# A change to a kernel

A Trainium2 kernel in Tile. Each change is traced through the code before it is run; then its result is given, and at the end why.

## The inputs

The reference program's inputs, by name, type and shape:

~~~text
L0_attn_x: float32 [32, 256, 128]
L0_attn_norm_gamma: float32 [128]
L0_attn_norm_beta: float32 [128]
L0_attn_in_w: float32 [128, 768]
L0_attn_in_b: float32 [768]
L0_attn_conv_w: float32 [256, 1, 3]
L0_attn_conv_b: float32 [256]
L0_attn_A_log: float32 [256, 64]
L0_attn_B_p: float32 [256, 64]
L0_attn_C_p: float32 [256, 64]
L0_attn_D_p: float32 [256]
L0_attn_out_w: float32 [256, 128]
L0_attn_out_b: float32 [128]
L0_ffn_gate_w: float32 [16, 128]
L0_ffn_Wg: float32 [16, 256, 128]
L0_ffn_Wu: float32 [16, 256, 128]
L0_ffn_Wd: float32 [16, 128, 256]
L0_ffn_Ws_g: float32 [256, 128]
L0_ffn_Ws_u: float32 [256, 128]
L0_ffn_Ws_d: float32 [128, 256]
L1_attn_qkv_w: float32 [128, 384]
L1_attn_qkv_b: float32 [384]
L1_attn_gate_w: float32 [128, 128]
L1_attn_gate_b: float32 [128]
L1_attn_ln_g: float32 [128]
L1_attn_ln_b: float32 [128]
L1_ffn_gate_w: float32 [128, 8]
L1_ffn_gate_b: float32 [8]
L1_ffn_w1: float32 [8, 128, 512]
L1_ffn_b1: float32 [8, 512]
L1_ffn_w2: float32 [8, 512, 128]
L1_ffn_b2: float32 [8, 128]
L1_ffn_ws1: float32 [128, 512]
L1_ffn_bs1: float32 [512]
L1_ffn_ws2: float32 [512, 128]
L1_ffn_bs2: float32 [128]
L2_attn_W_dq: float32 [128, 32]
L2_attn_W_uq: float32 [32, 128]
L2_attn_W_dkv: float32 [128, 32]
L2_attn_W_uk: float32 [32, 128]
L2_attn_W_uv: float32 [32, 128]
L2_attn_W_o: float32 [128, 128]
L2_ffn_base_W: float32 [128, 128]
L2_ffn_base_b: float32 [128]
L2_ffn_shared_A: float32 [16, 128]
L2_ffn_shared_B: float32 [128, 16]
L2_ffn_routed_A: float32 [6, 16, 128]
L2_ffn_routed_B: float32 [6, 128, 16]
L2_ffn_router_W: float32 [6, 128]
L2_ffn_router_b: float32 [6]
L3_attn_W_in: float32 [128, 128]
L3_attn_b_in: float32 [128]
L3_attn_W_out: float32 [128, 128]
L3_attn_b_out: float32 [128]
L3_attn_decay: float32 []
L3_attn_mix: float32 []
L3_ffn_in_proj_w: float32 [384, 128]
L3_ffn_in_proj_b: float32 [384]
L3_ffn_out_proj_w: float32 [128, 128]
L3_ffn_out_proj_b: float32 [128]
L3_ffn_ln1_g: float32 [128]
L3_ffn_ln1_b: float32 [128]
L3_ffn_ln2_g: float32 [128]
L3_ffn_ln2_b: float32 [128]
L3_ffn_w_group: float32 [128, 4]
L3_ffn_b_group: float32 [4]
L3_ffn_w_expert: float32 [4, 128, 2]
L3_ffn_b_expert: float32 [4, 2]
L3_ffn_w1: float32 [8, 128, 256]
L3_ffn_b1: float32 [8, 256]
L3_ffn_w2: float32 [8, 256, 128]
L3_ffn_b2: float32 [8, 128]
~~~

## The kernel

This version passes the check below. Parts that the changes do not touch are left out, as marked.

~~~python
import itertools
from contextlib import ExitStack
import numpy as np
import concourse.bass as bass
import concourse.tile as tile
from concourse import mybir
from concourse.masks import make_identity
F32 = mybir.dt.float32
BF16 = mybir.dt.bfloat16
F32R = mybir.dt.float32r
AF = mybir.ActivationFunctionType
ALU = mybir.AluOpType
# ... lines 13 to 16 left out
NB, SEQ, D = 32, 256, 128
NT = NB * SEQ // P
# ... lines 19 to 155 left out
        self.nc.vector.tensor_scalar(m, m, count - 0.5, None, ALU.is_lt)
        return m
    def to_channels(self, dst, pp, wk, stats, affine=None):
        nc = self.nc
        for blk in range(NBLK):
            xn = wk.tile([P, 4, D], F32, name="xn")
            for i in range(4):
                self.normed(xn[:, i, :], 4 * blk + i, *stats)
            t = pp.tile([P, 512], F32, name="t")
            self.transpose4(t, xn)
            if affine is None:
                nc.scalar.copy(dst[:, blk, :], t)
            else:
                nc.scalar.activation(
                    dst[:, blk, :], t, AF.Identity, bias=affine[1], scale=affine[0]
                )
class Norm:
    def __init__(self, K, pool, tag, double):
        self.nc, self.n = K.nc, 2 if double else 1
        self.st = pool.tile([P, NT, 6], F32, name=f"st_{tag}")
        self.mean, self.dif, self.m2 = (
            pool.tile([P, NT], F32, name=f"{n}_{tag}") for n in ("mean", "dif", "m2")
        )
        self.v, self.t, self.u, self.root = (
            pool.tile([P, self.n, NT], F32, name=f"{n}_{tag}") for n in ("v", "t", "u", "r")
        )
        self.r = self.root[:, 0, :]
        if double:
            self.r2 = self.root[:, 1, :]
    def take(self, src, lo, hi):
        for j in range(lo, hi):
            self.nc.vector.bn_stats(self.st[:, j, :], src[:, j, :])
    def close(self, lo, hi):
        for _ in self.steps(lo, hi):
            pass
    def steps(self, lo, hi):
        nc = self.nc
        st = self.st[:, lo:hi, :]
        mean, dif, m2 = (a[:, lo:hi] for a in (self.mean, self.dif, self.m2))
        v, t, u, r = (a[:, :, lo:hi] for a in (self.v, self.t, self.u, self.root))
        nc.vector.tensor_add(mean, st[:, :, 1], st[:, :, 4])
        yield
        nc.vector.tensor_scalar_mul(mean, mean, 0.5)
        yield
        nc.vector.tensor_sub(dif, st[:, :, 1], st[:, :, 4])
        yield
        nc.vector.tensor_mul(dif, dif, dif)
        yield
        nc.vector.tensor_add(m2, st[:, :, 2], st[:, :, 5])
        yield
        nc.vector.scalar_tensor_tensor(m2, dif, D / 4.0, m2, ALU.mult, ALU.add)
        yield
        nc.vector.tensor_scalar(v[:, 0], m2, 1.0 / D, LN_EPS, ALU.mult, ALU.add)
        yield
        if self.n == 2:
            nc.vector.tensor_scalar(
                v[:, 1], m2, (1.0 + LN_EPS) / D, LN_EPS**2, ALU.mult, ALU.add
            )
            yield
        ri, ti, vi = (a.bitcast(mybir.dt.int32) for a in (r, t, v))
        nc.vector.tensor_scalar(ti, vi, 1, None, ALU.logical_shift_right)
        yield
        nc.vector.tensor_scalar(ri, ti, -1.0, float(0x5F3759DF), ALU.mult, ALU.add)
        yield
        nc.vector.tensor_mul(t, r, r)
        yield
        nc.vector.tensor_mul(t, t, v)
        yield
        nc.vector.tensor_scalar(u, t, 0.375, -1.25, ALU.mult, ALU.add)
        yield
        nc.vector.tensor_mul(u, u, t)
        yield
        nc.vector.scalar_tensor_tensor(r, u, 1.875, r, ALU.add, ALU.mult)
        yield
        nc.vector.tensor_mul(t, r, r)
        yield
        nc.vector.tensor_mul(t, t, v)
        yield
        nc.vector.tensor_scalar(t, t, -0.5, 1.5, ALU.mult, ALU.add)
        yield
# ... lines 236 to 242 stand in the diff
        self.groups = ranks * NT * P // self.GROUP + self.NE
        self.count = self.NE * self.ROOM
        dram = K.pool(es, tag + "slots", 1, DRAM)
        self.rows = dram.tile([self.count, self.WIDE], F32, name=f"{tag}_rows")
        self.back = dram.tile([self.count + ranks * NT * P, D], F32, name=f"{tag}_back")
    def fill(self, pool):
        nc = self.K.nc
        n = 6
        blank = [pool.tile([P, n, self.WIDE], F32, name=f"blank{i}") for i in range(2)]
        for t in blank:
            nc.gpsimd.memset(t, 0.0)
        rows = self.rows.rearrange("(c p n) w -> c p n w", p=P, n=n)
        for i in range(self.count // P // n):
            t = blank[i % 2]
            nc.gpsimd.iota(
                t[:, :, D], pattern=[[1, n]], base=i * n * P, channel_multiplier=n,
                allow_small_or_imprecise_dtypes=True,
            )
            nc.gpsimd.dma_start(rows[i], t)
    def begin(self, pool, most):
        nc = self.K.nc
        self.every = pool.tile([P, P], BF16, name="every")
        self.first = pool.tile([P, P], BF16, name="first")
        nc.gpsimd.memset(self.every, 1.0)
        nc.gpsimd.affine_select(
            out=self.first, in_=self.every, pattern=[[1, P]], compare_op=ALU.is_gt, fill=0.0,
            base=0, channel_multiplier=-1,
        )
        self.go_on = pool.tile([P, self.NE, most], F32, name="go_on")
        nc.gpsimd.memset(self.go_on, 1.0)
        nc.gpsimd.memset(self.go_on[:, :, 0:1], 0.0)
        self.seen = pool.tile([P, self.NE], F32, name="seen")
        self.floor = pool.tile([P, self.NE], F32, name="floor")
        for t in (self.seen, self.floor):
            nc.gpsimd.iota(
                t, pattern=[[self.ROOM, self.NE]], base=0, channel_multiplier=0,
                allow_small_or_imprecise_dtypes=True,
            )
        n = NT * P // self.GROUP
        self.steps = pool.tile([P, n], F32, name="steps")
        nc.gpsimd.iota(
            self.steps, pattern=[[self.GROUP, n]], base=0, channel_multiplier=0,
            allow_small_or_imprecise_dtypes=True,
        )
        self.number = pool.tile([1, self.groups], F32, name="number")
        nc.gpsimd.iota(
# ... lines 289 to 294 stand in the diff
            channel_multiplier=1, allow_small_or_imprecise_dtypes=True,
        )
    def places(self, pool, bank, picks, out):
        NE = self.NE
        nc = self.K.nc
        n, most = picks[0].shape[1], self.go_on.shape[2]
        def new(name, dtype=F32):
            return pool.tile([P, NE * most], dtype, name=name)[:, 0 : NE * n]
        taken = new("taken", BF16).rearrange("p (e n) -> p e n", e=NE)
        turned = [m.rearrange("p n e -> p e n") for m in picks]
        if len(picks) == 1:
            nc.vector.tensor_copy(taken, turned[0])
        else:
            nc.vector.tensor_add(taken, *turned)
        yield
        yield "PE"
        t = bank()
        before, total = (
            (t[:, i, 0 : NE * n] if len(t.shape) == 3 else t[:, i * NE * n : (i + 1) * NE * n])
            .rearrange("p (e n) -> p e n", e=NE)
            for i in range(2)
        )
        nc.tensor.matmul(before, self.first, taken, start=True, stop=True)
        nc.tensor.matmul(total, self.every, taken, start=True, stop=True)
        sums = new("sums").rearrange("p (e n) -> p e n", e=NE)
        if n == most:
            nc.vector.tensor_tensor_scan(
                sums.rearrange("p e n -> p (e n)"), self.go_on.rearrange("p e n -> p (e n)"),
                total.rearrange("p e n -> p (e n)"), 0.0, ALU.mult, ALU.add,
            )
        else:
            for e in range(NE):
                nc.vector.tensor_tensor_scan(
                    sums[:, e, :], self.go_on[:, e, 0:n], total[:, e, :], 0.0, ALU.mult, ALU.add
                )
        slot = new("slot").rearrange("p (e n) -> p e n", e=NE)
        nc.vector.tensor_sub(slot, sums, total)
        nc.vector.tensor_add(slot, slot, before)
        yield
        nc.vector.tensor_add(slot, slot, self.seen.unsqueeze(2).to_broadcast([P, NE, n]))
        nc.vector.tensor_add(self.seen, self.seen, sums[:, :, n - 1])
        yield
        for m, u in zip(picks, out):
            mine = new("mine").rearrange("p (n e) -> p n e", e=NE)
            s = pool.tile([P, most], F32, name="place")[:, 0:n]
            nc.vector.tensor_mul(mine, m, slot.rearrange("p e n -> p n e"))
            yield
            nc.vector.tensor_reduce(s, mine, axis=AX.X, op=ALU.add)
            yield
            nc.vector.tensor_copy(u, s)
            yield
    def finish(self, pool, long, expert, start):
        NE, G, n = self.NE, self.GROUP, self.groups
        nc = self.K.nc
        most = NT * P // G
        count = pool.tile([P, NE], F32, name="count")
        nc.vector.tensor_sub(count, self.seen, self.floor)
        over = pool.tile([P, NE, most], F32, name="over")
        nc.vector.tensor_tensor(
            over, count.unsqueeze(2).to_broadcast([P, NE, most]),
            self.steps.unsqueeze(1).to_broadcast([P, NE, most]), ALU.is_gt,
        )
        need = pool.tile([P, NE], F32, name="need")
        nc.vector.tensor_reduce(need, over, axis=AX.X, op=ALU.add)
        end = pool.tile([P, NE], F32, name="end")
        nc.vector.tensor_tensor_scan(end, self.every[:, 0:NE], need, 0.0, ALU.mult, ALU.add)
        past = pool.tile([1, n, NE - 1], F32, name="past")
        nc.vector.tensor_tensor(
            past, self.number.unsqueeze(2).to_broadcast([1, n, NE - 1]),
            end[0:1, 0 : NE - 1].unsqueeze(1).to_broadcast([1, n, NE - 1]), ALU.is_ge,
        )
        which = pool.tile([1, n], F32, name="which")
        nc.vector.tensor_reduce(which, past, axis=AX.X, op=ALU.add)
        nc.vector.tensor_scalar(expert, which, float(long), None, ALU.mult)
        nc.vector.tensor_mul(
            past, past, need[0:1, 0 : NE - 1].unsqueeze(1).to_broadcast([1, n, NE - 1])
        )
        mine = pool.tile([1, n], F32, name="mine_of")
        nc.vector.tensor_reduce(mine, past, axis=AX.X, op=ALU.add)
        nc.vector.tensor_sub(mine, self.number, mine)
# ... lines 375 to 378 left out
        self.K.tc.declare_no_dep(ins, group=key, reason="rows that differ")
        self.K.tc.add_to_no_dep_group(key, ins)
    def send(self, slot, row):
        i = self.K.nc.gpsimd.indirect_dma_start(
            self.rows, bass.IndirectOffsetOnAxis(ap=slot, axis=0), row, None
        )
        self.free(self.tag + "send", i.ins)
    def result(self, place, row):
        i = self.K.nc.gpsimd.indirect_dma_start(
            self.back, bass.IndirectOffsetOnAxis(ap=place, axis=0), row, None
        )
        self.free(self.tag + "result", i.ins)
    def experts(self, w_all, expert, start, F, act):
        K, tag = self.K, self.tag
        nc = K.nc
        N, FC = self.GROUP // P, F // P
# ... lines 395 to 397 left out
        with ExitStack() as ps:
# ... lines 399 to 404 left out
            def fetch(g):
                at = nc.sync.value_load(
                    start[0:1, g : g + 1], min_val=0, max_val=self.count - self.GROUP
                )
                xs = gp.tile([P, N, self.WIDE], F32, name="xs")
                nc.sync.dma_start(
                    xs, self.rows[bass.ds(at, self.GROUP)].rearrange("(n p) w -> p n w", p=P)
# ... lines 412 to 472 left out
def l0_attn(K):
# ... lines 474 to 476 left out
    with ExitStack() as es:
# ... lines 478 to 512 left out
        for n in range(3):
            for row, t in ((0, 0), (2, SEQ - 1)):
                nc.gpsimd.affine_select(
                    out=valid, in_=valid, pattern=[[1, SEQ]], compare_op=ALU.not_equal, fill=0.0,
                    base=-(4 * n + row) * SEQ - t, channel_multiplier=SEQ,
# ... lines 518 to 605 left out
        py = K.pool(es, "a0py", 2, PSUM)
# ... lines 607 to 755 left out
    NE, CAP, F = 16, 32, 256
# ... lines 757 to 1001 left out
                        nc.scalar.activation(h[:, c, :], g, AF.Gelu)
                        nc.vector.tensor_mul(h[:, c, :], h[:, c, :], u)
                    if late:
                        lower(*late)
                    late = (e, hb, h)
                    if hb == 0 and e + 2 < NE:
                        experts.append(expert(e + 2))
            lower(*late)
        norm = K.next_norm()
        with ExitStack() as ps:
            bw = K.pool(ps, "f0b", 3)
            pt = K.pool(ps, "f0bt", 3, PSUM)
            po = K.pool(ps, "f0bo", 3, PSUM)
            def turn(b):
                t = pt.tile([P, 4, D], F32, name="t")
                put = bw.tile([P, 4, SEQ], F32, name="put")
                for g in range(4):
                    nc.tensor.transpose(
                        t[:, g, :], xs[:, g, b].rearrange("p a s -> p (a s)"), K.ident
                    )
                at, score = (tab[:, b // 8, k, b % 8, :] for k in range(2))
                nc.vector.tensor_tensor(
                    put, pos.unsqueeze(1).to_broadcast([P, 4, SEQ]),
                    at.unsqueeze(2).to_broadcast([P, 4, SEQ]), ALU.is_equal,
                )
                eo = bw.tile([P, 4, D], F32, name="eo")
                for g in range(4):
                    nc.scalar.activation(eo[:, g, :], t[:, g, :], AF.Copy, scale=score[:, g : g + 1])
                return put, eo
            def give(b, put, eo):
                o = po.tile([P, 2, D], F32, name="o")
                for h in range(2):
                    for g in range(4):
                        nc.tensor.matmul(
                            o[:, h, :], put[:, g, h * P : (h + 1) * P], eo[:, g, :],
                            start=g == 0, stop=g == 3,
                        )
                xb = K.x[:, 2 * b : 2 * b + 2, :]
                nc.vector.tensor_add(xb, xb, o)
            def sums(b):
                norm.take(K.x, 2 * b, 2 * b + 2)
                if b % 16 == 15:
                    norm.close(2 * b - 30, 2 * b + 2)
            late = []
            for b in range(NB + 2):
                if b < NB:
                    late.append((b, *turn(b)))
                if 0 < b <= NB:
                    give(*late.pop(0))
                if b > 1:
                    sums(b - 2)
def layer1(K):
    nc, ins = K.nc, K.ins
    NE, F = 8, 512
    FC, CHUNK = F // P, 16
    LONG = 2 * F + FC + D
    S = K.slots1
    before, after = K.norm_of_x, K.next_norm()
    def numbers(w, e, eng):
        eng.dma_start(w[:, 0:F], ins["f1_w1"][e])
        eng.dma_start(
            w[:, F : 2 * F].rearrange("p (c d) -> p c d", c=FC),
            ins["f1_w2"][e].rearrange("(c p) d -> p c d", p=P),
        )
        eng.dma_start(w[:, 2 * F : 2 * F + FC], ins["f1_b1"][:, e * FC : (e + 1) * FC])
    with ExitStack() as es:
        sp = K.pool(es, "l1", 1)
        xnT = sp.tile([P, NBLK, 512], F32, name="xnT")
        row = sp.tile([P, NT, S.WIDE], F32, name="row")
        weight = sp.tile([P, NT], F32, name="weight")
        nmr = sp.tile([P, NT], F32, name="nmr")
        expert = sp.tile([1, S.groups], mybir.dt.int32, name="expert")
        start = sp.tile([1, S.groups], mybir.dt.int32, name="start")
        b2 = sp.tile([3, NE + 1, D], BF16, name="b2")
        w = K.load(sp, "a1_w")
        wq, wkk, wv, wg = (w[:, i * D : (i + 1) * D] for i in range(4))
        cols = K.load(sp, "a1_cols")
        bq, bk, bg, gamma, beta = (cols[:, i : i + 1] for i in range(5))
        gate_w = K.load(sp, "f1_gate_w")
        gate_b = K.load_bcast(sp, "f1_gate_b", NE)
# ... lines 1082 to 1087 stand in the diff
            allow_small_or_imprecise_dtypes=True,
        )
        with ExitStack() as bs:
            bp = K.pool(bs, "l1b", 1)
            K.second_biases(bp, b2, "f1_b2")
            bv = sp.tile([3, D], BF16, name="bv")
            nc.vector.tensor_copy(
                bv, K.split(bp, K.load_rows(bp, "a1_bv"), K.parts(bp, 3), "bv")
            )
        three = S.every[0:3, :]
        tri = K.causal(sp)
        mask = sp.tile([P, 3, P], F32, name="mask")
        nc.gpsimd.memset(mask, 1.0)
        nc.gpsimd.tensor_copy(mask[:, 0, :], tri)
        nc.gpsimd.tensor_copy(mask[:, 2, :], tri)
        nbq = sp.tile([P, 1], F32, name="nbq")
        nc.vector.tensor_scalar_mul(nbq, bq, -1.0)
        rw = K.pool(es, "l1r", 1)
        lw = K.pool(es, "l1l", 2)
        active, ready, turned, logits, hold = [], [], [], {}, {}
        def settle(lo):
            hi = lo + CHUNK
            for _ in after.steps(lo, hi):
                yield
            nc.vector.scalar_tensor_tensor(
                nmr[:, lo:hi], after.mean[:, lo:hi], -1.0, after.r[:, lo:hi], ALU.mult, ALU.mult
            )
            yield
            for j in range(lo, hi):
                nc.scalar.activation(
                    row[:, j, 0:D], K.x[:, j, :], AF.Identity, bias=nmr[:, j : j + 1],
                    scale=after.r[:, j : j + 1],
                )
                if j % 4 == 3:
                    ready.append(j // 4)
                yield
        def gate(pt, pl):
            count = [g for g in active if hold.get(g[1])][:1]
            new = ready.pop(0) if ready else None
            old = turned.pop() if turned else None
            if new is not None:
                t = pt.tile([P, 512], F32, name="t")
                K.transpose4(t, row[:, 4 * new : 4 * new + 4, 0:D])
            if count or old is not None:
                u = pl.tile([P, 512], F32, name="u")
            if old is not None:
                out = u[:, 0 : 4 * NE].rearrange("p (n e) -> p n e", n=4)
                for i in range(4):
                    nc.tensor.matmul(
                        out[:, i, :], xnT[:, old, i * P : (i + 1) * P], gate_w, start=True,
                        stop=True,
                    )
            if new is not None:
                nc.scalar.copy(xnT[:, new, :], t)
                turned.append(new)
            if old is not None:
                lo, at = 4 * old // CHUNK * CHUNK, 4 * old % CHUNK
                if at == 0:
                    logits[lo] = lw.tile([P, CHUNK, NE], F32, name="lg")
                nc.vector.tensor_add(
                    logits[lo][:, at : at + 4, :], out,
                    gate_b.unsqueeze(1).to_broadcast([P, 4, NE]),
                )
                if at == CHUNK - 4:
                    active.append((choose(lo), lo))
            for g in count:
                hold[g[1]] = u[:, 256:512]
                go(g)
        def choose(lo):
            n, hi = CHUNK, lo + CHUNK
            lg = logits.pop(lo)
            def new(name, *shape):
                return rw.tile([P, n, *shape], F32, name=name)
            def wide(t):
                return t.unsqueeze(2).to_broadcast([P, n, NE])
            eq, best = new("eq", NE), new("best")
            tops, picks = [], []
            for i in range(2):
                m, pick = new(f"m{i}"), new(f"pick{i}", NE)
                nc.vector.tensor_reduce(m, lg, axis=AX.X, op=ALU.max)
# ... lines 1168 to 1186 left out
            yield from S.places(rw, lambda: hold.pop(lo), picks, slots)
# ... lines 1188 to 1190 left out
            w0 = row[:, lo:hi, D + 1]
# ... lines 1192 to 1195 left out
            for i in range(2):
                S.belongs(row, lo, n, i)
                if i == 1:
                    nc.gpsimd.tensor_copy(w0, weight[:, lo:hi])
                for j in range(lo, hi):
                    S.send(slots[i][:, j - lo : j - lo + 1], row[:, j, :])
# ... lines 1202 to 1323 left out
        with ExitStack() as ps:
# ... lines 1325 to 1354 left out
            ):
# ... lines 1356 to 1363 left out
                S.finish(rw, LONG, expert, start)
        qs.close()
        S.experts(w_all, expert, start, F, AF.Gelu)
HEADS, HD = 16, 8
# ... lines 1368 to 1373 left out
def attention(K, es, tag, rows, wq, wk, wv, qb, kb, wo, bias, dst, causal, more=None):
# ... lines 1375 to 1465 left out
        for i, (bias, to) in enumerate(((qb, qs[b % RING]), (kb, keys[b % RING]))):
# ... lines 1467 to 1526 left out
    def lower(b):
# ... lines 1528 to 1533 left out
        row = wp.tile([2 * HEADS, SEQ], F32R, name="row")
        nc.vector.tensor_copy(row, t.rearrange("n h q -> n (h q)"))
        for i in range(2):
            for j in range(2):
                r = i * HEADS + j * PAIRS
                at = 64 * j + TOP + i
                nc.sync.dma_start(
                    qs[b % RING][at : at + 1].bitcast(F32), row[r : r + PAIRS].bitcast(F32)
# ... lines 1542 to 1618 left out
        before = b - 1 if 1 <= b <= NB else None
# ... lines 1620 to 1645 left out
    with K.tc.manual_schedule(engines={nc.tensor.engine, nc.scalar.engine, nc.vector.engine}):
# ... lines 1647 to 1676 left out
        norm, after = K.norms
# ... lines 1678 to 1722 left out
    NE, R, CHUNK = 6, 16, 16
# ... lines 1724 to 1924 left out
        with K.tc.manual_schedule(engines={nc.tensor.engine, nc.scalar.engine, nc.vector.engine}):
# ... lines 1926 to 1933 left out
def l3_ffn(K):
    nc, ins = K.nc, K.ins
    NG, NE, F = 4, 8, 256
    FC, CHUNK = F // P, 8
    S = K.slots3
    LONG = 2 * F + FC + D
    with ExitStack() as es:
        sp = K.pool(es, "f3", 1)
        row = sp.tile([P, NT, S.WIDE], F32, name="y")
        y = row[:, :, 0:D]
        b2 = sp.tile([3, NE, D], BF16, name="b2")
        expert = sp.tile([1, S.groups], mybir.dt.int32, name="expert")
        start = sp.tile([1, S.groups], mybir.dt.int32, name="start")
        S.begin(sp, CHUNK)
        ln = K.load_bcast(sp, "f3_ln", 4 * D).rearrange("p (n d) -> p n d", n=4)
        after, first = K.norms
# ... lines 1950 to 1952 left out
        with ExitStack() as ps:
# ... lines 1954 to 2050 left out
            def choose(lo):
# ... lines 2052 to 2065 left out
                nc.vector.tensor_reduce(m, e, axis=AX.X, op=ALU.max)
                yield
                nc.vector.tensor_tensor(
                    best, e, m.unsqueeze(2).to_broadcast([P, n, NG]), ALU.is_equal
                )
                yield
                nc.vector.tensor_mul(best, best, order.unsqueeze(1).to_broadcast([P, n, NG]))
                yield
                nc.vector.tensor_reduce(m, best, axis=AX.X, op=ALU.max)
                yield
                nc.vector.tensor_tensor(
                    best, best, m.unsqueeze(2).to_broadcast([P, n, NG]), ALU.is_equal
                )
                yield
                both = new("both", 2, NG)
                nc.vector.tensor_mul(
                    both, le.rearrange("p n (g e) -> p n e g", e=2),
                    best.unsqueeze(2).to_broadcast([P, n, 2, NG]),
                )
                yield
                two = new("two", 2)
                nc.vector.tensor_reduce(two, both, axis=AX.X, op=ALU.add)
                yield
                high, low = new("high"), new("low")
                nc.vector.tensor_tensor(high, two[:, :, 0], two[:, :, 1], ALU.max)
                nc.vector.tensor_tensor(low, two[:, :, 0], two[:, :, 1], ALU.min)
                yield
                nc.vector.tensor_sub(low, low, high)
                nc.scalar.activation(low, low, AF.Exp)
                later = new("later")
                nc.vector.tensor_tensor(later, two[:, :, 1], two[:, :, 0], ALU.is_gt)
                yield
                pick = new("pick", NG, 2)
                nc.vector.tensor_mul(
                    pick[:, :, :, 1], best, later.unsqueeze(2).to_broadcast([P, n, NG])
                )
                nc.vector.scalar_tensor_tensor(low, low, 1.0, sum_g, ALU.add, ALU.mult)
                yield
                nc.vector.tensor_sub(pick[:, :, :, 0], best, pick[:, :, :, 1])
                nc.vector.reciprocal(row[:, lo:hi, D + 1], low)
                yield
                slot = lw.tile([P, n], mybir.dt.uint32, name="slot")
                yield from S.places(
                    rw, lambda: hold.pop(lo), [pick.rearrange("p n g e -> p n (g e)")], [slot]
                )
                for j in range(lo, hi):
                    S.send(slot[:, j - lo : j - lo + 1], row[:, j, :])
                    yield
            def go(g):
                before = [a for a in active if a[1] is not None][:1]
                if hold.get(g[1]) is True or (g[1] is not None and g not in before):
                    return
                word = next(g[0], g)
                if word is g:
                    active.remove(g)
                elif word == "PE":
                    hold[g[1]] = True
            def more(t, bank):
                if t is None:
                    while active or pairs or turned:
                        gate(bank)
                        for g in list(active):
                            go(g)
                    return
                b, p = t // PAIRS - 1, t % PAIRS
                for _ in range(2):
                    next(entering, None)
                if p == 7 and 0 <= b < NB:
                    after.take(y, 2 * b, 2 * b + 2)
                    two = K.x[:, 2 * b : 2 * b + 2, :]
                    nc.gpsimd.tensor_add(two, two, spread(2, 3))
                    if (2 * b + 2) % CHUNK == 0:
                        active.append((settle(2 * b + 2 - CHUNK), None))
                if p == 1 or t >= NB * PAIRS:
                    gate(bank)
                for g in list(active):
                    go(g)
            run = attention(
                K, ps, "f3", rows, wq, wk, wv, qb, kb, wo, bias, y, False, more
            )
# ... lines 2146 to 2151 stand in the diff
                pass
        with ExitStack() as ps:
            w_all = K.pool(ps, "f3wa", 1).tile([P, NE, LONG], F32, name="w_all")
            for e in range(NE):
                nc.sync.dma_start(w_all[:, e, 0:F], ins["f3_w1"][e])
                nc.sync.dma_start(
                    w_all[:, e, F : 2 * F].rearrange("p (c d) -> p c d", c=FC),
                    ins["f3_w2"][e].rearrange("(c p) d -> p c d", p=P),
                )
            nc.sync.dma_start(
                w_all[:, :, 2 * F : 2 * F + FC], ins["f3_b1"].rearrange("p (e c) -> p e c", c=FC)
            )
            nc.scalar.copy(w_all[0:3, :, 2 * F + FC :], b2)
            S.finish(K.pool(ps, "f3n", 1), LONG, expert, start)
            S.experts(w_all, expert, start, F, AF.Relu)
        dst = K.out.rearrange("(j p) d -> p j d", p=P)
        with ExitStack() as ps:
            ps.enter_context(K.tc.manual_schedule(engines={nc.scalar.engine, nc.vector.engine}))
            bp = K.pool(ps, "f3b", 4)
            last = first
            def join(i):
                t = S.results(bp, 0, i)
                nc.vector.tensor_add(y[:, i : i + 8, :], y[:, i : i + 8, :], t)
                last.take(y, i, i + 8)
            def close(lo, hi):
                last.close(lo, hi)
                nc.vector.scalar_tensor_tensor(
                    nmr[:, lo:hi], last.mean[:, lo:hi], -1.0, last.r[:, lo:hi], ALU.mult, ALU.mult
                )
                for j in range(lo, hi):
                    nc.scalar.activation(
                        y[:, j, :], y[:, j, :], AF.Identity, bias=nmr[:, j : j + 1],
                        scale=last.r[:, j : j + 1],
                    )
            def end(i):
                s = slice(i, i + 4)
                nc.vector.tensor_mul(y[:, s, :], y[:, s, :], spread(4, 2))
                nc.gpsimd.tensor_add(K.x[:, s, :], K.x[:, s, :], y[:, s, :])
                nc.sync.dma_start(dst[:, s, :], K.x[:, s, :])
            for q in range(5):
                if q < 4:
                    for i in (16 * q, 16 * q + 8):
                        join(i)
                    close(16 * q, 16 * q + 16)
                if q:
                    for i in range(16 * q - 16, 16 * q, 4):
                        end(i)
def build(tc, ins, out):
    with ExitStack() as es:
        K = Ctx(tc, ins, es)
        K.out = out
        K.slots1 = Slots(K, es, "f1", 2)
        K.slots3 = Slots(K, es, "f3", 1)
        for stage in (l0_attn, l0_ffn, layer1, l2_attn):
            stage(K)
        last = l3_ffn(K)
        middle(K, *next(last))
        for _ in last:
            pass
def layout(i):
    def col(*vs):
        return np.ascontiguousarray(
            np.concatenate([np.asarray(v).reshape(-1, P).T for v in vs], axis=1)
        )
    def row(v):
        return np.asarray(v).reshape(1, -1)
    L = {"x": np.asarray(i["L0_attn_x"]).reshape(NB * SEQ, D)}
    a = {k[8:]: np.asarray(v) for k, v in i.items() if k.startswith("L0_attn_")}
    L["a0_in_w"] = a["in_w"]
    L["a0_in_bu"] = row(a["in_b"][:256])
    L["a0_cols"] = col(a["norm_gamma"], a["norm_beta"], a["in_b"][256:])
    L["a0_D"] = a["D_p"].reshape(-1, 4).T
    L["a0_conv_w"] = a["conv_w"][:, 0, :].T
    L["a0_conv_b"] = row(a["conv_b"])
    for n, v in (("A", a["A_log"]), ("B", a["B_p"]), ("C", a["C_p"])):
        L["a0_" + n] = v.reshape(2, P, -1).transpose(0, 2, 1).reshape(P, P)
    L["a0_out_w"], L["a0_out_b"] = a["out_w"], row(a["out_b"])
    a = {k[7:]: np.asarray(v) for k, v in i.items() if k.startswith("L0_ffn_")}
    L["f0_gate_w"] = a["gate_w"].T
    L["f0_wsg"], L["f0_wsu"], L["f0_wsd"] = a["Ws_g"].T, a["Ws_u"].T, a["Ws_d"].T
# ... lines 2232 to 2236 left out
    L["a1_bv"] = row(a["qkv_b"][256:])
    a = {k[7:]: np.asarray(v) for k, v in i.items() if k.startswith("L1_ffn_")}
    L["f1_gate_w"], L["f1_gate_b"] = a["gate_w"], row(a["gate_b"])
# ... lines 2240 to 2242 left out
    L["f1_b2"] = np.concatenate([a["b2"], row(a["bs2"])])
# ... lines 2244 to 2254 left out
    L["f2_up"] = np.concatenate(
        [a["shared_B"].T, a["routed_B"].transpose(0, 2, 1).reshape(-1, D), row(a["base_b"])]
    )
    L["f2_router_w"], L["f2_router_b"] = a["router_W"].T, row(a["router_b"])
    a = {k[8:]: np.asarray(v) for k, v in i.items() if k.startswith("L3_attn_")}
    L["a3_w_in"], L["a3_w_out"] = a["W_in"].T, a["W_out"].T
    L["a3_b_in"], L["a3_b_out"] = col(a["b_in"]), row(a["b_out"])
    L["a3_dm"] = row(np.stack([a["decay"], a["mix"]]))
    a = {k[7:]: np.asarray(v) for k, v in i.items() if k.startswith("L3_ffn_")}
    w, b = a["in_proj_w"].T, row(a["in_proj_b"])
# ... lines 2265 to 2268 left out
    L["f3_wo"], L["f3_bo"] = a["out_proj_w"].T, row(a["out_proj_b"])
    L["f3_ln"] = row(np.stack([a["ln1_g"], a["ln1_b"], a["ln2_g"], a["ln2_b"]]))
# ... lines 2271 to 2273 left out
    L["f3_gate_b"] = row(np.concatenate([a["b_group"], a["b_expert"].reshape(-1)]))
# ... lines 2275 to 2291 left out
~~~

## The check

Each version is built for the chip and then run in the instruction-level simulator with its race detector on. The run must end, and the outputs must be finite and agree with the reference within bounds. A version can fail by a data race, a semaphore race, a deadlock, NaN or inf, wrong values, a read of memory that it has not written, or a refusal by the build. The simulator fills memory that was never written with NaN and refuses most reads of bytes that still belong to an earlier tile. Tile gives a tile its slot at its first write; tiles of one tag take their slots in the order in which the code first writes them, while other ready work may be reordered; a deadlock over slots is found when the kernel is built.

## Change 1, to the kernel above

~~~diff
--- before.py
+++ after.py
@@ -236,7 +236,7 @@
         nc.vector.tensor_mul(r, r, t)
         yield
 class Slots:
-    GROUP, WIDE, NE = 256, D + 2, 8
+    GROUP, WIDE, NE = 256, D + 16, 8
     ROOM = NT * P + GROUP
     def __init__(self, K, es, tag, ranks):
         self.K, self.tag, self.ranks = K, tag, ranks
@@ -289,6 +289,8 @@
             self.number, pattern=[[1, self.groups]], base=0, channel_multiplier=0,
             allow_small_or_imprecise_dtypes=True,
         )
+    def pad(self, row):
+        self.K.nc.gpsimd.memset(row[:, :, D + 2 :], 0.0)
     def belongs(self, row, j, n, rank):
         self.K.nc.gpsimd.iota(
             row[:, j : j + n, D], pattern=[[P, n]], base=self.count + (rank * NT + j) * P,
@@ -1082,6 +1084,7 @@
         shared = sp.tile([P, LONG], F32, name="shared")
         numbers(shared, NE, nc.sync)
         S.begin(sp, CHUNK)
+        S.pad(row)
         order = sp.tile([P, NE], F32, name="order")
         nc.gpsimd.iota(
             order, pattern=[[-1, NE]], base=NE, channel_multiplier=0,
@@ -2146,6 +2149,7 @@
             next(run)
             yield row.rearrange("p n w -> p (n w)"), itertools.islice(run, 3 * RING)
             S.belongs(row, 0, NT, 0)
+            S.pad(row)
             lw = K.pool(ps, "f3lw", 2)
             rw = K.pool(ps, "f3rw", 1)
             for _ in run:
~~~

### Trace

1. The diff, hunk by hunk.
- Hunk 1: `Slots.WIDE` goes from 130 to 144. It sizes the DRAM tile `rows`, the `blank` tiles in `fill`, `xs` in `fetch`, `row` in `layer1` (pool `l1`) and `row` in `l3_ffn` (pool `f3`, tag `y`), whose flat view is yielded to `middle`.
- Hunk 2: new method `pad`, a GpSimd memset of `row[:, :, 130:144]` in SBUF.
- Hunk 3: `S.pad(row)` in `layer1`, after `S.begin`.
- Hunk 4: `S.pad(row)` in `l3_ffn`, after the `yield` and `S.belongs(row, 0, NT, 0)`.

2. Constants. `D` = 128 and `transpose4` into `[P, 512]` with four row tiles fit P = 128. `NT` = 32·256/128 = 64, `ROOM` = 8192 + 256 = 8448, `count` = 8·8448 = 67584.

3. Does `fill` still cover every byte of `rows`? Trips: 67584 // 128 // 6 = 88, and 88·768 = 67584 exactly. Each `blank` is `[128, 6, 144]` and `nc.gpsimd.memset(t, 0.0)` writes all of it. Trip 0 writes iota at column 128 with base 0, trip 43 uses `blank[1]` with base 33024, trip 87 has base 66816 and ends at row 67583. The `dma_start(rows[i], t)` copies whole 576-byte rows. Columns 130 to 143 of `rows` therefore hold zeros. Each `blank` grows by 336 bytes a partition. `rows` grows from 35.1 MB to 38.9 MB, small against 24 GiB of HBM.

4. Is `pad` legal? The operand is SBUF, fp32, 128 partitions from dim 0, pattern 64 steps of 144 elements with a run of 14, starting at byte 520, a multiple of 4. The Trainium skill, "GPSIMD Engine Reference", lists memset among the engine's operations and bars only PSUM. The operand stays within its row: the last element is 63·144 + 143 = 9215 of 9216.

5. `layer1`: who writes each byte that `S.send(..., row[:, j, :])` reads? Columns 0 to 127 come from the activation in `settle`, column 128 from `belongs`, column 129 through `w0`, columns 130 to 143 from `pad`. `pad` is traced before any `send`, so the read-after-write edge is Tile's to draw. `free` only relaxes ordering among members of the `send` group, and `pad` is not in that group.

6. Does `pad` as the new first write of `row` move its slot? `sp` has one buffer and `row` is the only tile of its tag in the printed lines, so no earlier tile of its tag must be released first. No slot cycle forms.

7. Neighbours on GpSimd. Before it: the iota into `self.number`. After it: the iota into `order`. Different tiles, no read of the padded bytes. In `l3_ffn` the neighbour is `belongs`, writing column 128, disjoint from 130 to 143. Both instructions write the same partitions from the same cores, and neither reads.

8. `l3_ffn`: the flat view `row.rearrange("p n w -> p (n w)")` is lent to `middle`, now 9216 floats wide against 8320. Could `middle` overwrite the pad, or `pad` destroy live data? `build` resumes the generator only after `middle(K, *next(last))` returns, so `pad` is traced after every access by `middle`, in the same place as `belongs`. It touches neither `y` (columns 0 to 127) nor column 129. The body of `middle` is left out; a wider buffer still contains any slice within the first 8320 floats.

9. Can a `send` in `l3_ffn` be traced before `pad`? `send` uses `slot = lw.tile(...)`, and `lw` is bound only after `S.pad(row)`. A send during the `3 * RING` steps lent to `middle` would need `lw` unbound, so every `send` follows `pad`. Column 129 is written by the `reciprocal` in `choose` before them.

10. Space. Each `row` grows 64·14·4 = 3584 bytes a partition, from 33280 to 36864. `xs` is `[128, 2, 144]`, 112 bytes more per buffer. `l1` visibly holds `row`, `xnT` (32 KiB with NBLK = 16) and `shared` (1156·4 = 4624 bytes), and `w_all` of eight experts is about 36 KiB. `K.x` and the other pools are left out, so the total cannot be formed. No PSUM tile or semaphore changes.

11. Consumers. `fetch` loads `rows[ds(at, 256)]` as `[128, 2, 144]`, both sides sized by `WIDE`; `max_val` counts rows and is unchanged. The scatter moves one 576-byte run per partition with the same indices as before. How `experts` slices `xs` is left out; the index and weight stay at columns `D` and `D + 1`, and the added columns are finite zeros.

12. Weighing. No printed line shows a fault. The riskiest new access is the `send` read of columns 130 to 143 of the lent `row` in `l3_ffn`, closed by `S.pad(row)` placed after the `yield` and before `lw` exists. The remaining risks are 3.5 KiB more SBUF and unseen uses of `WIDE`. The forecast is a pass.

Verdict before the run: it passes the check (chance of passing: 82 in 100).

### Result

The version passed the check. It also gave the right result on a Trainium2 chip.

## Why change 1 passed

A near version read memory that it had not written, or went out of bounds:

~~~text
RuntimeError: Attempt to read data for sbuf tensor row_6018 (id: 611) accessed memory that's potentially conflicting with
  - xs_3404 (line 801, 
~~~

From that version to this one:

~~~diff
--- before.py
+++ after.py
@@ -290,4 +290,6 @@
             allow_small_or_imprecise_dtypes=True,
         )
+    def pad(self, row):
+        self.K.nc.gpsimd.memset(row[:, :, D + 2 :], 0.0)
     def belongs(self, row, j, n, rank):
         self.K.nc.gpsimd.iota(
@@ -1083,4 +1085,5 @@
         numbers(shared, NE, nc.sync)
         S.begin(sp, CHUNK)
+        S.pad(row)
         order = sp.tile([P, NE], F32, name="order")
         nc.gpsimd.iota(
@@ -2147,4 +2150,5 @@
             yield row.rearrange("p n w -> p (n w)"), itertools.islice(run, 3 * RING)
             S.belongs(row, 0, NT, 0)
+            S.pad(row)
             lw = K.pool(ps, "f3lw", 2)
             rw = K.pool(ps, "f3rw", 1)
~~~

`S.send` passes `row[:, j, :]` to the indirect DMA, so it reads all `WIDE` columns. Widening from `D + 2` = 130 to `D + 16` = 144 adds columns 130 to 143. In `layer1` the existing writers cover only 0 to 127, 128 (`belongs`) and 129 (`w0`). The deciding rule is the check's: most reads of bytes that still belong to an earlier tile are refused, and this DMA's read is one of them. `nc.gpsimd.memset(row[:, :, D + 2 :], 0.0)` writes those 14 columns under the tile's own name before any `send`.

The near version had the wide row without `pad`. Its message names `row_6018` as the tile read and `xs_3404` as the earlier owner. The `l3_ffn` tile is named `y`, and the `row` in `attention` is written whole by its `tensor_copy` and is not touched by the diff, so this is the `row` of `layer1`, read by `send` while its tail still held an `xs` tile, likely the one of `l0_ffn`. In `layer1`, `S.pad(row)` after `S.begin(sp, CHUNK)` closes it. At width 130 every column had a writer, which protected the same `send` line.

The second call follows the `yield`, so it is traced after `middle` has used the lent buffer; its absence alone is not run. Whether stale tail bytes would alter results on a chip is also not run.

The trace in hindsight. Step 5 decided it, naming a writer for each of the 144 columns that `send` reads; for `l3_ffn`, step 9 showed that every `send` follows `pad` and the `reciprocal` that writes column 129. Step 12 ranked the `l3_ffn` read riskiest, while the near version failed first at the `row` of `layer1`. Steps 2 and 10 inferred P = 128 and NBLK = 16 from left-out lines. Step 5 leaned on the left-out write through `w0` for the first rank, step 8 on the unseen `middle`, step 11 on the unseen slicing of `xs`. The pass settles the open doubts: 3584 more bytes per `row` fit in SBUF, and the unseen uses of `WIDE` stay right.

To carry over. When a tile is widened and a DMA reads its whole row, name the writer of each new column under that tile's name before the first read. For a buffer lent to another stage, check that the fill is traced after the loan ends.
